# A change to a kernel

A Trainium2 kernel in raw Bass. Each change is traced through the code before it is run; then its result is given, and at the end why.

## The inputs

From the reference program:

~~~python
kernel_name = 'mk_perceiver_d2_seqx_r8_9f3bbb'
~~~

The reference program's inputs, by name, type and shape:

~~~text
x: float32 [8, 32, 256]
ctx_2048: float32 [8, 512, 256]
mask_BxSx4224_bf0: bool [8, 32, 528]
L0_xattn_ln_w: float32 [256]
L0_xattn_ln_b: float32 [256]
L0_xattn_wq: float32 [2048, 256]
L0_xattn_wq_scale: float32 []
L0_xattn_q_in_scale: float32 [256]
L0_xattn_wqx: float32 [2048, 256]
L0_xattn_wqx_scale: float32 []
L0_xattn_qx_in_scale: float32 [256]
L0_xattn_wk: float32 [1024, 256]
L0_xattn_wk_scale: float32 []
L0_xattn_k_in_scale: float32 [256]
L0_xattn_wv: float32 [1024, 256]
L0_xattn_wv_scale: float32 []
L0_xattn_v_in_scale: float32 [256]
L0_xattn_w_kv_x: float32 [2048, 256]
L0_xattn_qln_w: float32 [128]
L0_xattn_qln_b: float32 [128]
L0_xattn_kln_w: float32 [128]
L0_xattn_kln_b: float32 [128]
L0_xattn_qxln_w: float32 [128]
L0_xattn_qxln_b: float32 [128]
L0_xattn_kxln_w: float32 [128]
L0_xattn_kxln_b: float32 [128]
L0_xattn_wproj: float32 [256, 4096]
L0_xattn_proj_w_scale: float32 []
L0_xattn_proj_in_scale: float32 []
L0_xattn_proj_smooth: float32 [4096]
L0_attn_Wq: float32 [256, 256]
L0_attn_Wk: float32 [256, 256]
L0_attn_Wv: float32 [256, 256]
L0_attn_Wo: float32 [256, 256]
L0_ffn_w_router: float32 [2, 256]
L0_ffn_w_fc: float32 [2, 1024, 256]
L0_ffn_w_proj: float32 [2, 256, 1024]
L1_xattn_wq: float32 [256, 256]
L1_xattn_wk: float32 [256, 256]
L1_xattn_wv: float32 [256, 256]
L1_xattn_wo: float32 [256, 256]
L1_attn_x_q: float32 [1, 1, 256]
L1_attn_x_k: float32 [1, 1, 256]
L1_attn_x_v: float32 [1, 1, 256]
L1_attn_Wq: float32 [256, 256]
L1_attn_Wk: float32 [256, 256]
L1_attn_Wv: float32 [256, 256]
L1_attn_emb0: float32 [1, 1, 256]
L1_attn_emb1: float32 [1, 1, 256]
L1_ffn_router_weight: float32 [64, 256]
L1_ffn_gate_up_proj: float32 [64, 256, 192]
L1_ffn_down_proj: float32 [64, 96, 256]
~~~

## The kernel

This version passes the check below. Parts that the changes do not touch are left out, as marked.

~~~python
from contextlib import ExitStack
import concourse.bass as bass
from concourse import mybir
from concourse.alu_op_type import AluOpType as ALU
F32 = mybir.dt.float32
F32R = mybir.dt.float32r
BF16 = mybir.dt.bfloat16
I16 = mybir.dt.int16
I32 = mybir.dt.int32
ACT = mybir.ActivationFunctionType
X = mybir.AxisListType.X
P = 128
NB, S, D = 8, 32, 256
TB = P // S
NT = NB * S // P
CC = D // P
KV = 512
KT = KV // P
HD, NH, NG = 128, 16, 8
# ... lines 20 to 27 left out
SCHMITT = 0.001
ME, MI, MK, CAP = 64, 96, 8, 128
MC = ME * MI // P
SLOTS = 6
VEC = {}
# ... lines 33 to 39 left out
QX, K_, V_, Q_ = range(4)
# ... lines 41 to 43 left out
    def step(ins):
        done[0] += 1
        ins.then_inc(sem, 1)
        eng.wait_ge(sem, done[0])
    return step
def program(nc, A, out, stages):
    ctx = ExitStack()
    with ctx:
# ... lines 52 to 59 left out
        ctx_slots, ctx_slots_r = sb2("ctx_slots", [P, 4096])
# ... lines 61 to 67 left out
        work, work_r = sb2("work", [P, 5120])
# ... lines 69 to 72 left out
        part = sb("part", [P, NT, D])
# ... lines 74 to 79 left out
        ident = sb("ident", [P, P])
# ... lines 81 to 98 left out
        krs = sb("krs", [P, NB * KT * NG])
        ktmp = sb("ktmp", [P, NB * KT * NG])
# ... lines 101 to 112 left out
        ps = ctx.enter_context(nc.psum_tensor("ps", [P, 8, 512], F32))
# ... lines 114 to 135 left out
        cat_core, cat_x = qxT, qT
# ... lines 137 to 141 left out
        prob = work[:, 0:2048].rearrange("p (n o) -> p n o", n=4)
# ... lines 143 to 157 left out
        wpj = ctx_slots[:, 0:4096].rearrange("p (n o) -> p n o", o=D)
# ... lines 159 to 163 left out
        ctxN_all = [w16[:, :].rearrange("p (b k d) -> p b k d", b=TB, k=KT),
                    kvx[:, 0:4096].rearrange("p (b k d) -> p b k d", b=TB, k=KT)]
# ... lines 166 to 169 left out
        pDT = work[:, 2560:3584].rearrange("p (t k q) -> p t k q", t=NT, k=KT)
# ... lines 171 to 173 left out
        we = qx_r[:, 2048:3584].rearrange("p (w c o) -> p w c o", w=3, c=CC)
        emb = qx_r[:, 3584:4096].rearrange("p (w o) -> p w o", w=2)
        xx = work[:, 0:512].rearrange("p (n s) -> p n s", s=S)
        mix = work[:, 512:2048].rearrange("p (w c t) -> p w c t", w=3, c=CC)
        hold = work[:, 2048:3072]
        seen = work[:, 3072:4096]
        bits = work[:, 4096:4608].bitcast(BF16).rearrange("p (w j t) -> p w j t", w=2, j=2)
        bitf = work[:, 0:1024]
# ... lines 182 to 188 stand in the diff
        w_parts = qo_r[:, :].rearrange("p (m n) -> p m n", m=2)[:, :, 0:(SLOTS - 1) * 768] \
            .rearrange("p m (n o) -> p m n o", o=768)
        w_parts5 = w16_r[:, 0:1536].rearrange("p (m o) -> p m o", m=2)
# ... lines 192 to 211 left out
        def vcol(name, c=0, n=1):
            at = VEC[name][0] + c
            return vec[:, at:at + n]
        ld_x, ld_vec, ld_wkx, ld_wqx, ld_wkv, ld_wq, ld_wp1, ld_wp2 = (
# ... lines 216 to 226 left out
        ct_high, tile_high, tile_low, wp_high, wp_low = (
            sem(n) for n in ("ct_high", "tile_high", "tile_low", "wp_high", "wp_low"))
        k_done, k_summed, k_rs = sem("k_done"), sem("k_summed"), sem("k_rs")
# ... lines 230 to 234 left out
        core_done, cat_y, cat_done = sem("core_done"), sem("cat_y"), sem("cat_done")
        half1_done, half1_copied, half2_done = sem("half1_done"), sem("half1_copied"), sem("half2_done")
        ld_norm_sel, sel_rounded, kt_done, kt_copied = sem("ld_norm_sel"), sem("sel_rounded"), sem("kt_done"), sem("kt_copied")
# ... lines 238 to 240 left out
        qb_high, qb_low, kb_high, kb_low, nb_high, nb_low, xt_high = (
            sem(n) for n in ("qb_high", "qb_low", "kb_high", "kb_low", "nb_high", "nb_low", "xt_high"))
# ... lines 243 to 254 left out
        e_mixed, eq_done, ev_exp, e_bits, ev_ready, es_done, es_shift, es_exp, e_blocks, eo_done = (
            sem("e_" + n) for n in ("mixed", "q_done", "v_exp", "bits", "v_ready", "s_done", "s_shift", "s_exp",
# ... lines 257 to 263 left out
        x_ready = sem("x_ready")
        block = ctx.enter_context(nc.Block())
        UNITS = [(w, T, j) for w, n in ((QX, 4), (K_, 2), (V_, 2), (Q_, 4)) for j in range(n) for T in range(NT)]
        NORMED = [u for u in UNITS if u[0] != V_]
        FILL = [("key", i) for i in range(32)] + [x for i in range(16) for x in (("qp", i), ("key", 32 + i))]
# ... lines 269 to 281 stand in the diff
                     ps[m * 32:(m + 1) * 32, B_BANKS[n], m * P:(m + 1) * P]) for m in range(4)]
        def normed_no(n):
            return NORMED.index(UNITS[n])
# ... lines 285 to 287 left out
        def _(sp):
# ... lines 289 to 291 left out
            sp.dma_start(ident[:, :], A["ident"]).then_inc(ld_vec, 16)
# ... lines 293 to 315 left out
            sp.dma_start(wproj, A["wproj"][:, 0:NH, :]).then_inc(ld_wp1, 16)
# ... lines 317 to 320 left out
            sp.dma_start(w8[0:NB * NG, :], A["norm_sel"]).then_inc(ld_norm_sel, 16)
            load_ctxT(10)
            sp.dma_start(kv_r[:, :], A["wb"]).then_inc(ld_wb, 16)
            sp.wait_ge(half1_done, 1)
            sp.dma_start(wproj, A["wproj"][:, NH:2 * NH, :]).then_inc(ld_wp2, 16)
# ... lines 326 to 334 left out
            sp.wait_ge(vx_done, NG)
# ... lines 336 to 351 left out
            sp.wait_ge(x_ready, stages)
# ... lines 353 to 355 left out
        def _(pool):
# ... lines 357 to 364 left out
            def tile_low_part(t):
                pool.wait_ge(tile_high, t + 1)
                at = ctxT[:, (t // KT) % 2, :, (t % KT) * P:(t % KT + 1) * P]
                nc.gpsimd.tensor_tensor(ctx_lo[:, (t // KT) % 2, :, (t % KT) * P:(t % KT + 1) * P], at,
                                        ctx_hi[:, t % 4, :, :], ALU.subtract).then_inc(tile_low, 1)
# ... lines 370 to 372 left out
                tiles_ahead(f, tile_low_part)
            for f in range(6, FIRST_FILL):
                tiles_ahead(f, tile_low_part)
# ... lines 376 to 382 stand in the diff
            def round_cat(n, dst):
                pool.wait_ge(cat_y, n + 1)
                step(nc.gpsimd.tensor_tensor(s32[:, n % 2, :], ybf[:, n % 2, :], tbf[:, n % 2, :], ALU.add))
                i0, i1 = s32[:, n % 2, :], tbf[:, n % 2, :]
                if dst.shape[1] == 4:
                    i0 = i0.rearrange("p (h t) -> p h t", h=4)
                    i1 = i1.rearrange("p (h t) -> p h t", h=4)
                else:
# ... lines 391 to 397 stand in the diff
                T, gp = n // 4, n % 4
                round_cat(n, cat_core[:, 4 * gp:4 * gp + 4, T * P:(T + 1) * P])
                for f in range(CORE_FILL[n], CORE_FILL[n + 1]):
                    tiles_ahead(f, tile_low_part)
            def values_low(b):
                pool.wait_ge(nb_high, b + 1)
                nc.gpsimd.tensor_tensor(ctxN_low[:, b % 2], ctxN[:, b % 2], ctxN_high[:, b % 2],
                                        ALU.subtract).then_inc(nb_low, 1)
            for b in range(NB):
                for p in range(4):
# ... lines 408 to 410 left out
                    nc.gpsimd.tensor_scalar(prob[:, p, :], prob[:, p, :], xinv[:, p:p + 1], None,
# ... lines 412 to 414 left out
            for g in range(NG):
# ... lines 416 to 418 left out
            def weights_low(n, i):
                pool.wait_ge(w_high, i * SLOTS + (n + 1))
                nc.gpsimd.tensor_tensor(w_part(1, n), slots[n], w_part(0, n), ALU.subtract).then_inc(w_low, 1)
# ... lines 422 to 430 left out
        def _(act):
            act.wait_ge(ld_vec, 16 * 2)
            for n in range(4):
                act.wait_ge(cn_done, n + 1)
                nc.scalar.activation(wc[:, 2 * n:2 * n + 2, :].rearrange("p g c -> p (g c)"), ps[:, n, :],
                                     ACT.Copy).then_inc(cn_copied, 1)
            act.wait_ge(h_turned, 1)
            for c in range(CC):
                nc.scalar.activation(hT[:, c, :], ps[:, 7, c * 256:(c + 1) * 256], ACT.Identity,
                                     bias=vcol("ln_b", c), scale=vcol("ln_w", c)).then_inc(h_copied, 1)
            for n in range(4):
                act.wait_ge(ct_done, n + 1)
                c, half = n // 2, n % 2
                nc.scalar.activation(wcT_hi[:, c, half * 512:(half + 1) * 512], ps[:, 4 + n % 2 if n < 2 else n - 2, :],
                                     ACT.Copy).then_inc(ct_high, 1)
            def tile_high_part(t):
                act.wait_ge(ld_ctxT[(t // KT) % 2], 16 * (t // KT // 2 + 1))
                if t >= 4:
                    act.wait_ge(k_done, 2 * (t - 3))
                nc.scalar.activation(ctx_hi[:, t % 4, :, :], ctxT[:, (t // KT) % 2, :, (t % KT) * P:(t % KT + 1) * P],
                                     ACT.Copy).then_inc(tile_high, 1)
            def weights_high_part(n):
# ... lines 453 to 461 left out
                for c in range(CC):
                    last = nc.scalar.activation(w_hi[w == Q_][:, n % 2, c], wt[:, c, j * 512:(j + 1) * 512], ACT.Copy,
                                                scale=vcol("sc_qx", w * CC + c))
                last.then_inc(wp_high, 1)
            def fill(f):
                tiles_ahead(f, tile_high_part)
                kind, i = FILL[f]
                if kind == "key":
                    act.wait_ge(k_done, i + 1)
                    b, k = i // 8, i % 8
                    for h in range(4):
                        col = kss[:, k // 2, b, (k % 2) * 4 + h:(k % 2) * 4 + h + 1]
                        at = ps[:, f % 2, h * HD:(h + 1) * HD]
                        last = nc.scalar.activation(at, at, ACT.Square, accum_out=col)
                    last.then_inc(k_summed, 1)
                else:
                    g, c = i // 2, i % 2
                    act.wait_ge(qp_done, i + 1)
                    dst = qp[:, c, :, g * 64:(g + 1) * 64].rearrange("p b (h s) -> p h b s", h=HQ)
                    nc.scalar.activation(dst, ps[:, f % 2, :].rearrange("p (h b s) -> p h b s", h=HQ, b=NB),
                                         ACT.Copy).then_inc(qp_copied, 1)
            for t in range(TILE_LEAD):
                tile_high_part(t)
            for f in range(6):
                fill(f)
            for n in range(2):
                weights_high_part(n)
            for f in range(6, FIRST_FILL):
                fill(f)
            act.wait_ge(rsc_ready, 1)
            def turned(m):
                w, T, j = NORMED[m]
                act.wait_ge(qn_turned, m + 1)
                dst, scale, bias = {QX: (qxT, axw[:, 0:1], axw[:, 1:2]),
                                    K_: (kT, vcol("kln_w"), vcol("kln_b")),
                                    Q_: (qT, vcol("qln_w"), vcol("qln_b"))}[w]
                nc.scalar.activation(dst[:, 4 * j:4 * j + 4, T * P:(T + 1) * P],
                                     ps[:, 6 + m % 2, :].rearrange("p (h t) -> p h t", h=4),
                                     ACT.Identity, bias=bias, scale=scale).then_inc(qn_copied, 1)
            m = 0
            for n, (w, T, j) in enumerate(UNITS):
                if n % 2 == 0 and 2 <= n // 2 + 1 < len(UNITS) // 2:
                    weights_high_part(n // 2 + 1)
                if w == V_:
                    act.wait_ge(proj_done, n + 1)
                    nc.scalar.activation(vv[:, T, j * 512:(j + 1) * 512], ps[:, 2 + n % 4, :], ACT.Copy,
                                         scale=vcol("ws", V_)).then_inc(v_copied, 1)
                if n >= 4 and UNITS[n - 4][0] != V_:
                    turned(m)
                    m += 1
# ... lines 512 to 525 stand in the diff
            def queries_high(b):
                if b == 0:
                    act.wait_ge(qp_copied, 16)
                    act.wait_ge(s_done, NT)
                if b >= 2:
                    act.wait_ge(xs_done, 4 * (b - 1))
                nc.scalar.activation(q_high[:, b % 2], qp[:, :, b, :], ACT.Copy).then_inc(qb_high, 1)
            def keys_high(b):
# ... lines 534 to 536 left out
                nc.scalar.activation(ctxT_high[:, b % 2], ctxT[:, b % 2], ACT.Copy).then_inc(kb_high, 1)
            def values_high(b):
                act.wait_ge(ld_ctxN[b % 2], 16 * (b // 2 + 1))
                nc.scalar.activation(ctxN_high[:, b % 2], ctxN[:, b % 2], ACT.Copy).then_inc(nb_high, 1)
            def turned_high(b, p):
                act.wait_ge(xt_done, 4 * b + p + 1)
# ... lines 543 to 549 stand in the diff
            nc.scalar.activation(w8_r[0:NB * NG, :], w8[0:NB * NG, :], ACT.Copy).then_inc(sel_rounded, 1)
            act.wait_ge(kt_done, 1)
            nc.scalar.activation(krT[0], ps[0:NB * NG, 4, :], ACT.Copy).then_inc(kt_copied, 1)
            def r_copy(b, p):
# ... lines 554 to 556 left out
                nc.scalar.activation(rsb[:, p % 2, :], ps[:, 4, :], ACT.Copy).then_inc(xr_copied, 1)
            def x_exp(b, p):
# ... lines 559 to 561 left out
                nc.scalar.activation(prob[:, p, :], ps[:, p, :], ACT.Exp, bias=xnm[:, p:p + 1], scale=SM,
                                     accum_out=xsum[:, p:p + 1]).then_inc(xs_exp, 1)
            def x_out(b):
                act.wait_ge(xo_done, b + 1)
                nc.scalar.activation(qp[:, 0, b, :], ps[:, 6, :], ACT.Copy).then_inc(xo_copied, 1)
# ... lines 567 to 592 left out
            for n in range(2):
                act.wait_ge(bq_done, n + 1)
                nc.scalar.activation(qkB[:, 0, 2 * n:2 * n + 2, :].rearrange("p j t -> p (j t)"), ps[:, n, :],
                                     ACT.Copy).then_inc(bq_copied, 1)
            for T in range(NT):
                act.wait_ge(bs_shift, T + 1)
                nc.scalar.activation(sB[:, T], sB[:, T], ACT.Exp, scale=AH ** -0.5).then_inc(bs_exp, 1)
                act.wait_ge(bv_done, T + 1)
                nc.scalar.activation(vB[:, T, :], ps[:, T, :], ACT.Copy).then_inc(bv_copied, 1)
# ... lines 602 to 611 left out
            for n in range(2 * FU):
# ... lines 613 to 615 left out
                nc.scalar.activation(halfC[:, n % 4, :], ps[:, n % 4, :], ACT.Copy, scale=0.5).then_inc(ch_half, 1)
                if n == 0:
                    act.wait_ge(cl_shift, 1)
                    nc.scalar.activation(c2[:, 1], c2[:, 0], ACT.Exp).then_inc(cl_exp, 1)
# ... lines 620 to 624 left out
            nc.scalar.activation(qD[:, :, :].rearrange("p c t -> p (c t)"), ps[:, 0, :], ACT.Copy).then_inc(dq_copied, 1)
            for T in range(NT):
                act.wait_ge(ds_max, T + 1)
                nc.scalar.activation(pD[:, T, :], ps[:, 3 + T, :], ACT.Exp, bias=xnm[:, T:T + 1], scale=D ** -0.5,
                                     accum_out=xsum[:, T:T + 1])
                nc.scalar.activation(pDn[:, T, :], ps[:, 5 - 4 * T, 0:S], ACT.Exp, bias=xnm[:, T:T + 1],
                                     scale=D ** -0.5, accum_out=xsum[:, 2 + T:3 + T]).then_inc(ds_exp, 1)
            act.wait_ge(dv_done, 1)
            nc.scalar.activation(vD[:, :, :].rearrange("p t o -> p (t o)"), ps[:, 2, :], ACT.Copy).then_inc(dv_copied, 1)
            for T in range(NT):
                act.wait_ge(dt_done, T + 1)
                nc.scalar.activation(pDT[:, T, :, :].rearrange("p k q -> p (k q)"), ps[:, 6 + T, :],
                                     ACT.Copy).then_inc(dt_copied, 1)
# ... lines 638 to 645 stand in the diff
                if not first:
                    act.wait_ge(dn_done, i * SLOTS + (n + 1 - SLOTS))
                nc.scalar.activation(w_part(0, n), slots[n], ACT.Copy).then_inc(w_high, 1)
            for n in range(3):
                weights_high(n, 0, first=True)
            act.wait_ge(es_shift, 1)
            nc.scalar.activation(work[:, 1536:1792], work[:, 1536:1792], ACT.Exp).then_inc(es_exp, 1)
            copy_h(5)
            act.wait_ge(h_copied, 2 + 5)
            nc.scalar.activation(hT_parts[:, 0, :, :], hT[:, :, :], ACT.Copy).then_inc(h_high, 1)
            act.wait_ge(fl_shift, 1)
            nc.scalar.activation(work[:, 0:128], work[:, 0:128], ACT.Exp).then_inc(fl_exp, 1)
            def hidden(n, i, first=False, split=True):
# ... lines 659 to 667 left out
                nc.scalar.activation(hw_parts[:, 0, n % 3, :], hwF[:, n % 2, :], ACT.Copy).then_inc(hw_high, 1)
# ... lines 669 to 676 left out
        def _(dve):
            step = steps(dve, dve_step)
            def rsqrt(y, v, tmp, done=None):
                step(nc.vector.tensor_scalar(y.bitcast(I32), v.bitcast(I32), -0.5, float(0x5f3759df), ALU.mult, ALU.add))
                for i in range(3):
                    step(nc.vector.tensor_tensor(tmp, y, y, ALU.mult))
                    step(nc.vector.scalar_tensor_tensor(out=tmp, in0=tmp, scalar=-0.5, in1=v, op0=ALU.mult, op1=ALU.mult))
                    last = nc.vector.scalar_tensor_tensor(out=y, in0=tmp, scalar=1.5, in1=y, op0=ALU.add, op1=ALU.mult)
# ... lines 685 to 688 left out
            def layer_norm(n, src, dst):
# ... lines 690 to 695 left out
                nc.vector.tensor_scalar(ve[:, :], mv[:, :, 1], EPS, None, ALU.add).then_inc(ln_ve, 1)
# ... lines 697 to 713 left out
            for n in range(4):
                dve.wait_ge(ct_high, n + 1)
                c, half = n // 2, n % 2
                nc.vector.tensor_tensor(wcT_lo[c][:, half * 512:(half + 1) * 512], ps[:, 4 + n % 2 if n < 2 else n - 2, :],
                                        wcT_hi[:, c, half * 512:(half + 1) * 512], ALU.subtract).then_inc(ct_copied, 1)
# ... lines 719 to 730 left out
            nc.vector.tensor_tensor(work_r[:, 2048:4096], sq, tq, ALU.subtract).then_inc(xq_ready, 1)
# ... lines 732 to 774 left out
            for T in range(NT):
# ... lines 776 to 779 left out
                if T == 0:
                    dve.wait_ge(qn_turned, len(NORMED))
                step(nc.vector.tensor_reduce(m16, sv, X, ALU.max))
                nc.vector.tensor_tensor(pv, sv, m16.unsqueeze(2).broadcast_to([P, NH, S]),
                                        ALU.subtract).then_inc(s_shift, 1)
            for T in range(NT):
# ... lines 786 to 788 left out
                step(nc.vector.tensor_reduce(ssum[:, n16], pv, X, ALU.add))
                step(nc.vector.reciprocal(sinv[:, n16], ssum[:, n16]))
                step(nc.vector.tensor_tensor(pv, pv, sinv[:, n16].unsqueeze(2).broadcast_to([P, NH, S]), ALU.mult))
                for b in range(TB):
                    r = slice(b * S, (b + 1) * S)
                    last = nc.vector.transpose(ptb[r, T * NH:(T + 1) * NH, r], selfp[r, T, :]
                                               .rearrange("p (h t) -> p h t", h=NH))
                last.then_inc(s_blocks, 1)
            def clip_cat(n, src, scale, shape):
                if n >= 2:
                    dve.wait_ge(cat_done, n - 1)
                step(nc.vector.tensor_tensor(s32[:, n % 2, :].rearrange(*shape[:1], **shape[1]), src, scale, ALU.mult))
# ... lines 801 to 805 left out
            for n in range(8):
                T, gp = n // 4, n % 4
                dve.wait_ge(core_done, n + 1)
                clip_cat(n, ps[:, 4 + n % 4, :].rearrange("p (h t) -> p h t", h=4),
                         rsm[:, 4 * gp:4 * gp + 4].unsqueeze(2).broadcast_to([P, 4, P]),
                         ("p (h t) -> p h t", dict(h=4)))
            def queries_low(b):
                dve.wait_ge(qb_high, b + 1)
                nc.vector.tensor_tensor(q_low[:, :, b, :], qp[:, :, b, :], q_high[:, b % 2],
                                        ALU.subtract).then_inc(qb_low, 1)
            def keys_low(b):
# ... lines 817 to 828 stand in the diff
                dve.wait_ge(xs_exp, n + 1)
                nc.vector.reciprocal(xinv[:, n % 4:n % 4 + 1], xsum[:, n % 4:n % 4 + 1]).then_inc(xs_inv, 1)
            def turned_copy(n):
# ... lines 832 to 838 stand in the diff
                nc.vector.tensor_copy(qp[:, 1, b, :], ps[:, 7, :]).then_inc(xo_copied, 1)
            for b in range(NB):
                for p in range(4):
# ... lines 842 to 844 left out
                    step(nc.vector.tensor_tensor_reduce(out=ps[:, p, :], in0=ps[:, p, :], in1=rsb[:, p % 2, :],
                                                        scale=1.0, scalar=-3.0e38, op0=ALU.mult, op1=ALU.max,
# ... lines 847 to 849 left out
                    if b + 1 < NB and p == 0:
                        queries_low(b + 1)
# ... lines 852 to 854 left out
                        turned_copy(n - 4)
                    if b + 1 < NB and p == 0:
                        keys_low(b + 1)
# ... lines 858 to 867 stand in the diff
            x_out(NB - 1)
            for g in range(NG):
                dve.wait_ge(vx_done, g + 1)
                clip_cat(8 + g, ps[:, g % 4, :].rearrange("p (b h s) -> p h b s", b=NB, h=HQ),
                         rsm[:, NH + 2 * g:NH + 2 * g + 2].unsqueeze(2).unsqueeze(3).broadcast_to([P, HQ, NB, S]),
                         ("p (h b s) -> p h b s", dict(h=HQ, b=NB)))
            dve.wait_ge(half2_done, 1)
            for T in range(NT):
                step(nc.vector.tensor_tensor(part[:, T, :], part[:, T, :], ps[:, 6 + T, 0:D], ALU.add))
                last = nc.vector.scalar_tensor_tensor(out=x[:, T, :], in0=part[:, T, :], scalar=osc[:, 0:1],
                                                      in1=x[:, T, :], op0=ALU.mult, op1=ALU.add)
            last.then_inc(x_ready, 1)
            dve.wait_ge(x_ready, 1)
            def softmax_shift(scores, dst, rows, mask, done):
                m, n = dst.shape[1], dst.shape[2]
                step(nc.vector.tensor_tensor(dst, scores, mask.unsqueeze(1).unsqueeze(1).broadcast_to([P, m, n, S]),
                                             ALU.add))
                top = rows.rearrange("p (m n) -> p m n", m=m)
                step(nc.vector.tensor_reduce(top, dst, X, ALU.max))
                nc.vector.tensor_tensor(dst, dst, top.unsqueeze(3).broadcast_to([P, m, n, S]),
                                        ALU.subtract).then_inc(done, 1)
            def softmax_blocks(e, rows, inv, done):
                m, n = e.shape[1], e.shape[2]
                tot = rows.rearrange("p (m n) -> p m n", m=m)
                step(nc.vector.tensor_reduce(tot, e, X, ALU.add))
                step(nc.vector.reciprocal(inv, rows))
                step(nc.vector.tensor_tensor(e, e, inv.rearrange("p (m n) -> p m n", m=m).unsqueeze(3)
                                             .broadcast_to([P, m, n, S]), ALU.mult))
# ... lines 896 to 899 left out
            def add_to_x(src, n):
                for T in range(NT):
                    last = nc.vector.tensor_tensor(x[:, T, :], x[:, T, :], src[:, T * D:(T + 1) * D], ALU.add)
                last.then_inc(x_ready, 1)
                dve.wait_ge(x_ready, n)
# ... lines 905 to 911 left out
            for T in range(NT):
                dve.wait_ge(bs_done, T + 1)
                nc.vector.tensor_tensor(sB[:, T].rearrange("p (j m) t -> p m j t", m=4),
                                        ps[:, 4 * T:4 * T + 4, 0:4 * S].rearrange("p m (j t) -> p m j t", t=S),
                                        causal[:, :].unsqueeze(1).unsqueeze(1).broadcast_to([P, 4, 4, S]),
                                        ALU.add).then_inc(bs_read, 1)
# ... lines 918 to 920 left out
                nc.vector.tensor_tensor(sB[:, T], sB[:, T], top.unsqueeze(2).broadcast_to([P, NH, S]),
                                        ALU.subtract).then_inc(bs_shift, 1)
# ... lines 923 to 941 left out
            last.then_inc(x_ready, 1)
            dve.wait_ge(x_ready, 2)
# ... lines 944 to 949 left out
            nc.vector.tensor_tensor(lg, logits, top.unsqueeze(2).broadcast_to([P, NT, FE]),
                                    ALU.subtract).then_inc(cl_shift, 1)
# ... lines 952 to 972 left out
            nc.vector.nop().then_inc(x_ready, 1)
# ... lines 974 to 976 left out
            for T in range(NT):
# ... lines 978 to 981 left out
                nc.vector.tensor_scalar(xnm[:, T:T + 1], xmx[:, T:T + 1], -(D ** -0.5), None, ALU.mult) \
                    .then_inc(ds_max, 1)
            for T in range(NT):
                dve.wait_ge(ds_exp, T + 1)
                for b in range(TB):
                    r = slice(b * S, (b + 1) * S)
                    last = nc.vector.transpose(ptb[r, T, r], pDn[r, T, :])
                last.then_inc(d_blocks, 1)
            step(nc.vector.tensor_tensor(xmx[:, 0:2], xsum[:, 0:2], xsum[:, 2:4], ALU.add))
            step(nc.vector.reciprocal(xinv[:, 0:2], xmx[:, 0:2]))
            dve.wait_ge(do_done, NT)
            for T in range(NT):
                nc.vector.tensor_scalar(oD[:, T, :], ps[:, 0, T * D:(T + 1) * D], xinv[:, T:T + 1], None,
                                        ALU.mult).then_inc(do_norm, 1)
            dve.wait_ge(dx_done, 1)
            add_to_x(ps[:, 2, :], 4)
            layer_norm(5, x, hn).then_inc(ln_out, 1)
            dve.wait_ge(h_copied, 2 + 4)
# ... lines 1000 to 1024 stand in the diff
            dve.wait_ge(es_exp, 1)
# ... lines 1026 to 1036 stand in the diff
                                    ALU.subtract).then_inc(h_low, 1)
            dve.wait_ge(fl_done, 1)
            logits = ps[:, 6, 0:NT * ME].rearrange("p (t e) -> p t e", t=NT)
            step(nc.vector.tensor_reduce(smx[:, 0:2], logits, X, ALU.max))
            nc.vector.tensor_tensor(prF, logits, smx[:, 0:2].unsqueeze(2).broadcast_to([P, NT, ME]),
                                    ALU.subtract).then_inc(fl_shift, 1)
            dve.wait_ge(fl_exp, 1)
            step(nc.vector.tensor_reduce(ssum[:, 0:2], prF, X, ALU.add))
            step(nc.vector.reciprocal(sinv[:, 0:2], ssum[:, 0:2]))
            step(nc.vector.tensor_tensor(prF, prF, sinv[:, 0:2].unsqueeze(2).broadcast_to([P, NT, ME]), ALU.mult))
# ... lines 1047 to 1053 left out
            step(nc.vector.tensor_reduce(ssum[:, 2:4], top8, X, ALU.add))
            step(nc.vector.reciprocal(sinv[:, 2:4], ssum[:, 2:4]))
# ... lines 1056 to 1070 left out
            nc.vector.tensor_tensor(wpB[0:ME, :], r1F[0:ME, :], midF[0:ME, :], ALU.subtract).then_inc(f_parts, 1)
            def hidden_low(n, i, first=False):
# ... lines 1073 to 1075 left out
                nc.vector.tensor_tensor(hw_parts[:, 1, n % 3, :], hwF[:, n % 2, :], hw_parts[:, 0, n % 3, :],
                                        ALU.subtract).then_inc(hw_low, 1)
            def weigh(n, i, first=False):
                at = i * SLOTS + (n + 1)
                dve.wait_ge(silu_done, at)
# ... lines 1081 to 1084 left out
                dve.wait_ge(t1_done, at)
                dve.wait_ge(wt_done, at)
# ... lines 1087 to 1102 left out
            last.then_inc(x_ready, 1)
        @block.tensor
        def _(pe):
# ... lines 1106 to 1130 left out
            def fill(f):
                if f >= 2:
                    kind, i = FILL[f - 2]
                    pe.wait_ge(k_summed if kind == "key" else qp_copied, i + 1)
                kind, i = FILL[f]
                if kind == "key":
                    b, k = i // 8, i % 8
                    pe.wait_ge(tile_low, i // 2 + 1)
                    cols = slice((k % 2) * 512, (k % 2 + 1) * 512)
                    for at, (tp, wp) in enumerate(PARTS):
                        for c in range(CC):
                            tile = ctx_lo[:, b % 2, c, (k // 2) * P:(k // 2 + 1) * P] if tp else ctx_hi[:, i // 2 % 4, c, :]
                            last = mm(ps[:, f % 2, :], tile, wcT_lo[c][:, cols] if wp else wcT_hi[:, c, cols],
                                      start=(at == 0 and c == 0), stop=(at == 2 and c == CC - 1))
                    last.then_inc(k_done, 1)
                else:
                    g, c = i // 2, i % 2
                    pe.wait_ge(qn_copied, 8)
                    mm(ps[:, f % 2, :], wc[:, g, c * P:(c + 1) * P], qxT[:, 2 * g:2 * g + 2, :], start=True,
                       stop=True).then_inc(qp_done, 1)
            pe.wait_ge(ct_copied, 4)
            pe.wait_ge(cn_copied, 4)
            for f in range(FIRST_FILL):
                fill(f)
            pe.wait_ge(xq_ready, 1)
            def turn_heads(m):
# ... lines 1157 to 1159 left out
                for h in range(4):
                    last = nc.tensor.transpose(ps[:, 6 + m % 2, h * P:(h + 1) * P], qn[:, m % 4, h * HD:(h + 1) * HD],
                                               ident[:, :])
                last.then_inc(qn_turned, 1)
            m = 0
            for n, (w, T, j) in enumerate(UNITS):
# ... lines 1166 to 1178 left out
                if n >= 4 and UNITS[n - 4][0] != V_:
                    turn_heads(m)
                    m += 1
# ... lines 1182 to 1190 stand in the diff
            for T in range(NT):
                for h in range(NH):
                    for b in range(TB):
                        tok = slice(T * P + b * S, T * P + (b + 1) * S)
# ... lines 1195 to 1201 stand in the diff
                if gp == 0:
                    pe.wait_ge(s_blocks, T + 1)
                if n >= 4:
                    pe.wait_ge(cat_y, n - 3)
                for i in range(2):
                    g = 2 * gp + i
                    last = mm(ps[:, 4 + n % 4, i * 256:(i + 1) * 256], vv[:, T, g * HD:(g + 1) * HD],
                              ptb[:, T * NH + 2 * g:T * NH + 2 * g + 2, :], start=True, stop=True)
                last.then_inc(core_done, 1)
                for f in range(CORE_FILL[n], CORE_FILL[n + 1]):
                    fill(f)
            def project(h, cat, done=None):
                for T in range(NT):
                    last = mm(ps[:, 6 + T, 0:D], cat[:, h, T * P:(T + 1) * P], wproj[:, h, :],
                              start=(h == 0), stop=(h == NH - 1))
                if h == NH - 1:
                    last.then_inc(done, 1)
# ... lines 1219 to 1222 left out
            def x_scores(b, p):
# ... lines 1224 to 1226 left out
                for c in range(CC):
                    queries = (q_high[:, b % 2, c, p * P:(p + 1) * P], q_low[:, c, b, p * P:(p + 1) * P])
                    keys = (ctxT_high[:, b % 2, c, :], ctx_lo[:, b % 2, c, :])
                    for at, (qpart, kpart) in enumerate(PARTS):
                        last = mm(ps[:, p, :], queries[qpart], keys[kpart], start=(c == 0 and at == 0),
                                  stop=(c == CC - 1 and at == 2))
                last.then_inc(xs_done, 1)
            def x_norms(b, p):
                n = 4 * b + p
                if n:
                    pe.wait_ge(xr_copied, n)
                mm(ps[:, 4, :], norm_sel[:, n, :], krT[0], start=True, stop=False)
                mm(ps[:, 4, :], norm_sel[:, n, :], krT[1], start=False, stop=True).then_inc(xr_done, 1)
# ... lines 1240 to 1249 stand in the diff
                pe.wait_ge(xt_copied, 4 * (b + 1))
                pe.wait_ge(nb_low, b + 1)
                if b:
                    pe.wait_ge(xo_copied, 2 * b)
                for c in range(CC):
                    for k in range(KT):
                        values = [v[:, b % 2, k, c * P:(c + 1) * P] for v in (ctxN_high, ctxN_low)]
                        for at, (vpart, ppart) in enumerate(PARTS):
# ... lines 1258 to 1263 stand in the diff
                if b == 1:
# ... lines 1265 to 1290 stand in the diff
            x_outputs(NB - 1)
            pe.wait_ge(xo_copied, 2 * NB)
            pe.wait_ge(ld_masks, 16 * 5)
            pe.wait_ge(ld_wp2, 16)
            for g in range(NG + 3):
                if g < NG:
# ... lines 1297 to 1302 left out
                if g >= 3:
                    pe.wait_ge(cat_done, 8 + g - 2)
                    if g == 3:
                        pe.wait_ge(xo_copied, 2 * NB)
                    for h in (2 * (g - 3), 2 * (g - 3) + 1):
                        project(h, cat_x, half2_done)
            def turn(src, bank, done):
                for c in range(CC):
                    for T in range(NT):
                        last = nc.tensor.transpose(ps[:, bank, c * 256 + T * P:c * 256 + (T + 1) * P],
                                                   src[:, T, c * P:(c + 1) * P], ident[:, :])
# ... lines 1314 to 1320 left out
            def tokens(bank, src, wt, done):
                for T in range(NT):
                    for c in range(CC):
                        last = mm(ps[:, bank, T * D:(T + 1) * D], src[:, c, T * P:(T + 1) * P], wt[:, c, :],
                                  start=(c == 0), stop=(c == CC - 1))
                last.then_inc(done, 1)
# ... lines 1327 to 1395 left out
            for T in range(NT):
# ... lines 1397 to 1401 left out
                for b in range(TB):
                    tok = slice(T * P + b * S, T * P + (b + 1) * S)
# ... lines 1404 to 1407 left out
            tokens(2, hT, wd[:, 2], dv_done)
            for T in range(NT):
                pe.wait_ge(ds_exp, T + 1)
                for k in range(KT):
                    last = nc.tensor.transpose(ps[:, 6 + T, k * P:(k + 1) * P], pD[:, T, k * P:(k + 1) * P], ident[:, :])
                last.then_inc(dt_done, 1)
            pe.wait_ge(dv_copied, 1)
            for T in range(NT):
# ... lines 1416 to 1419 left out
                mm(ps[:, 0, T * D:(T + 1) * D], ptb[:, T, :], vD[:, T, :], start=True, stop=False, skip_group_check=True)
                for k in range(KT):
                    for b in range(TB):
                        last = mm(ps[b * S:(b + 1) * S, 0, T * D:(T + 1) * D], pDT[:, T, k, b * S:(b + 1) * S],
                                  ctxN_all[T][:, b, k, :], start=False, stop=(k == KT - 1),
                                  tile_position=(0, b * S), skip_group_check=True)
                last.then_inc(do_done, 1)
            pe.wait_ge(do_norm, 2)
            turn(oD, 1, dot_done)
            pe.wait_ge(dot_copied, 1)
# ... lines 1430 to 1441 stand in the diff
                    for b in range(TB):
                        tok = slice(T * P + b * S, T * P + (b + 1) * S)
                        last = mm(ps[b * S:(b + 1) * S, 3 + m, T * 64 + j * S:T * 64 + (j + 1) * S],
                                  bits[m * RB:(m + 1) * RB, 0, j, tok], bits[m * RB:(m + 1) * RB, 1, j, tok],
# ... lines 1446 to 1448 left out
            pe.wait_ge(ev_ready, 1)
            for T in range(NT):
                for h in range(RH):
                    m, j = h % 2, h // 2
                    last = mm(ps[:, 5, T * D + h * RB:T * D + (h + 1) * RB], ptb[:, m * 4 + T * 2 + j, :],
                              vE[:, T, h * RB:(h + 1) * RB], start=True, stop=True)
# ... lines 1455 to 1462 left out
            def gate_up(n, i):
                pe.wait_ge(w_low, i * SLOTS + (n + 1))
                for half in range(2):
                    for at, (wp, hp) in enumerate(PARTS):
# ... lines 1467 to 1483 left out
            def token_weights(n, i):
                at = i * SLOTS + n
# ... lines 1486 to 1496 left out
            def step(n, i, first=False, last_turn=False):
                if not (last_turn and n + 2 >= SLOTS):
                    m, j = (n + 2) % SLOTS, i + (n + 2) // SLOTS
                    pe.wait_ge(hw_done, i * SLOTS + (n + 1))
                    gate_up(m, j)
                    token_weights(m, j)
                down(n, i, first=first and n == 0, last_one=last_turn and n == SLOTS - 1)
# ... lines 1504 to 1581 left out
~~~

## The check

Each version is built for the chip and then run in the instruction-level simulator with its race detector on. The run must end, and the outputs must be finite and agree with the reference within bounds. A version can fail by a data race, a semaphore race, a deadlock, NaN or inf, wrong values, a read of memory that it has not written, or a refusal by the build. The simulator fills memory that was never written with NaN and refuses most reads of bytes that still belong to an earlier tile. The race detector takes semaphore waits and drains, with what follows from them, as order. Queue order serves between TensorE's matmuls and transposes, except in the row-tile case below; on another engine it does not order a compute instruction's write after an earlier compute instruction's read, whatever the distance. It also counts as data races, when nothing orders them, two engines on one PSUM bank and 32-partition quadrant, reads included; two matmuls from different row tiles of one tiling mode into one bank and quadrant; and two Pool instructions in which different Q7 cores both read or both write the same 16 partitions, the cores being counted from each operand's start partition. A wait on an engine's compute instruction covers its earlier compute instructions. Most reads of SBUF or PSUM bytes last written under another tensor's name are refused, padding included.

## Change 1, to the kernel above

~~~diff
--- before.py
+++ after.py
@@ -182,7 +182,8 @@
         vE = work[:, 1024:1536].rearrange("p (t o) -> p t o", t=NT)
         sE = work[:, 1536:1792].rearrange("p (m n t) -> p m n t", m=2, t=S)
         y1 = work[:, 2048:2560].rearrange("p (t o) -> p t o", t=NT)
-        y0 = work[:, 2560:3072].rearrange("p (t o) -> p t o", t=NT)
+        xe = work[:, 4608:5120].rearrange("p (t o) -> p t o", t=NT)
+        e10 = work[:, 1792:2048]
         sel = kv_r[:, 0:3072].bitcast(I16)
         sel_bf = kv_r[:, 0:3072].bitcast(BF16)
         slots = [kvx[:, n * 768:(n + 1) * 768] for n in range(SLOTS)]
@@ -269,13 +270,15 @@
         FILL += [("key", i) for i in range(48, 8 * NB)]
         FIRST_FILL = 10
         AFTER = [FIRST_FILL + 2 * (n + 1) for n in range(len(UNITS))]
-        CORE_FILL = [AFTER[-1] + 10 + n for n in (0, 1, 2, 3, 4, 6, 8, 10, 12)]
+        CORE_FILL = [AFTER[-1] + 12 + n for n in (0, 1, 2, 3, 4, 5, 6, 8, 10)]
         TILE_LEAD = 3
         def tiles_ahead(f, split):
             kind, i = FILL[f]
             if kind == "key" and i % 2 == 0 and i // 2 + TILE_LEAD < NB * KT:
                 split(i // 2 + TILE_LEAD)
         B_BANKS = (2, 3, 4, 5, 6, 7, 2, 3)
+        def turn_bank(n):
+            return 5 if n < 4 * (NB - 1) else n % 4
         def diagonal(n):
             T, j = n // 4, n % 4
             return [(atBT[m * 32:(m + 1) * 32, j, T * P:(T + 1) * P],
@@ -376,7 +379,7 @@
             for n in range(len(UNITS)):
                 for f in range(AFTER[n] - 2, AFTER[n]):
                     tiles_ahead(f, tile_low_part)
-            for f in range(AFTER[-1], AFTER[-1] + 2):
+            for f in range(AFTER[-1], AFTER[-1] + 4):
                 tiles_ahead(f, tile_low_part)
             pool.wait_ge(proj_done, len(UNITS))
             nc.gpsimd.memset(w8[:, :], 0.0).then_inc(ptb_zero, 1)
@@ -391,7 +394,7 @@
                     i0 = i0.rearrange("p (h t) -> p h t", h=2)
                     i1 = i1.rearrange("p (h t) -> p h t", h=2)
                 nc.gpsimd.tensor_tensor(dst, i0, i1, ALU.subtract).then_inc(cat_done, 1)
-            for f in range(AFTER[-1] + 2, CORE_FILL[0]):
+            for f in range(AFTER[-1] + 4, CORE_FILL[0]):
                 tiles_ahead(f, tile_low_part)
             pool.wait_ge(qp_done, 16)
             for n in range(8):
@@ -512,14 +515,17 @@
                 for f in range(AFTER[n] - 2, AFTER[n]):
                     fill(f)
             while m < len(NORMED):
+                if m == len(NORMED) - 2:
+                    for f in range(AFTER[-1], AFTER[-1] + 2):
+                        fill(f)
                 turned(m)
                 m += 1
-            for f in range(AFTER[-1], AFTER[-1] + 2):
+            for f in range(AFTER[-1] + 2, AFTER[-1] + 4):
                 fill(f)
             for T in range(NT):
                 act.wait_ge(s_shift, T + 1)
                 nc.scalar.activation(selfp[:, T, :], selfp[:, T, :], ACT.Exp, scale=SM).then_inc(s_exp, 1)
-                for f in range(AFTER[-1] + 2 + 4 * T, AFTER[-1] + 6 + 4 * T):
+                for f in range(AFTER[-1] + 4 + 4 * T, AFTER[-1] + 8 + 4 * T):
                     fill(f)
             for f in range(AFTER[-1] + 10, len(FILL)):
                 fill(f)
@@ -543,7 +549,8 @@
                 if b:
                     act.wait_ge(xo_done, b)
                 nc.scalar.activation(pT_parts[0][:, :, p * P:(p + 1) * P],
-                                     ps[:, 5, :].rearrange("p (k q) -> p k q", k=KT), ACT.Copy).then_inc(xt_high, 1)
+                                     ps[:, turn_bank(4 * b + p), :].rearrange("p (k q) -> p k q", k=KT),
+                                     ACT.Copy).then_inc(xt_high, 1)
             queries_high(0)
             keys_high(0)
             act.wait_ge(ld_norm_sel, 16)
@@ -638,8 +645,8 @@
             act.wait_ge(dot_done, 1)
             nc.scalar.activation(oDT[:, :, :].rearrange("p c t -> p (c t)"), ps[:, 1, :], ACT.Copy).then_inc(dot_copied, 1)
             copy_h(4)
-            act.wait_ge(eq_done, 3)
-            nc.scalar.activation(vE[:, :, :].rearrange("p t o -> p (t o)"), ps[:, 2, :], ACT.Exp, scale=-1.0) \
+            act.wait_ge(eq_done, 1)
+            nc.scalar.activation(vE[:, :, :].rearrange("p t o -> p (t o)"), ps[:, 2, :], ACT.Tanh, scale=0.5) \
                 .then_inc(ev_exp, 1)
             def weights_high(n, i, first=False):
                 act.wait_ge(ld_slot[n], (i + 1) * 16)
@@ -817,12 +824,15 @@
                 dve.wait_ge(kb_high, b + 1)
                 nc.vector.tensor_tensor(ctx_lo[:, b % 2], ctxT[:, b % 2], ctxT_high[:, b % 2],
                                         ALU.subtract).then_inc(kb_low, 1)
-            queries_low(0)
-            keys_low(0)
             dve.wait_ge(k_summed, 8 * NB)
             kv = kss[:, :, :, :].rearrange("p k b g -> p (k b g)")
             step(nc.vector.tensor_scalar(kv, kv, 1.0 / HD, EPS, ALU.mult, ALU.add))
             rsqrt(krs[:, :], kv, ktmp[:, :], k_rs)
+            queries_low(0)
+            keys_low(0)
+            dve.wait_ge(half1_done, 1)
+            for T in range(NT):
+                nc.vector.tensor_copy(part[:, T, :], ps[:, 6 + T, 0:D]).then_inc(half1_copied, 1)
             dve.wait_ge(kt_copied, 1)
             nc.vector.tensor_tensor(krT[1], ps[0:NB * NG, 4, :], krT[0], ALU.subtract).then_inc(kt_copied, 1)
             def sum_inverse(n):
@@ -832,7 +842,7 @@
                 p = n % 4
                 dve.wait_ge(xt_high, n + 1)
                 nc.vector.tensor_tensor(pT_parts[1][:, :, p * P:(p + 1) * P],
-                                        ps[:, 5, :].rearrange("p (k q) -> p k q", k=KT),
+                                        ps[:, turn_bank(n), :].rearrange("p (k q) -> p k q", k=KT),
                                         pT_parts[0][:, :, p * P:(p + 1) * P], ALU.subtract).then_inc(xt_copied, 1)
             def x_out(b):
                 dve.wait_ge(xo_done, b + 1)
@@ -858,10 +868,6 @@
                     if p:
                         sum_inverse(n - 1)
                 sum_inverse(4 * b + 3)
-                if b == 0:
-                    dve.wait_ge(half1_done, 1)
-                    for T in range(NT):
-                        nc.vector.tensor_copy(part[:, T, :], ps[:, 6 + T, 0:D]).then_inc(half1_copied, 1)
             x_out(NB - 2)
             for p in range(4):
                 turned_copy(4 * (NB - 1) + p)
@@ -1000,25 +1006,28 @@
             hv = hT[:, :, :].rearrange("p c (b s) -> p (c b) s", s=S)
             nc.vector.tensor_scalar(xx[:, :, 0:1], hv[:, :, 0:1], -1.0, None, ALU.mult)
             step(nc.vector.tensor_tensor(xx[:, :, 1:S], hv[:, :, 0:S - 1], hv[:, :, 1:S], ALU.subtract))
-            for w in range(3):
+            for w in (2, 0, 1):
                 for c in range(CC):
                     last = nc.vector.scalar_tensor_tensor(out=mix[:, w, c, :], in0=work[:, c * 256:(c + 1) * 256],
                                                           scalar=vcol("xmix", w * CC + c), in1=hT[:, c, :],
                                                           op0=ALU.mult, op1=ALU.add)
                 last.then_inc(e_mixed, 1)
-            dve.wait_ge(eq_done, 3)
+            nc.vector.tensor_tensor(xe, x[:, :, :], emb[:, 0, :].unsqueeze(1).broadcast_to([P, NT, D]), ALU.add)
+            nc.vector.tensor_tensor(e10, emb[:, 1, :], emb[:, 0, :], ALU.subtract)
+            nc.vector.memset(hold.rearrange("p (n s) -> p n s", s=S)[:, :, 0:1], 0.0)
             for w in range(2):
-                nc.vector.tensor_scalar(hold[:, w * 512:(w + 1) * 512], ps[:, w, :], -SCHMITT, None, ALU.is_ge)
-                last = nc.vector.tensor_scalar(seen[:, w * 512:(w + 1) * 512], ps[:, w, :], SCHMITT, None, ALU.is_gt)
-            step(last)
-            step(nc.vector.memset(hold.rearrange("p (n s) -> p n s", s=S)[:, :, 0:1], 0.0))
-            step(nc.vector.tensor_tensor_scan(bitf, hold, seen, 0.0, ALU.min, ALU.max))
-            nc.vector.tensor_scalar(bits.rearrange("p w j t -> p (w j t)"), bitf, 2.0, -1.0, ALU.mult,
-                                    ALU.add).then_inc(e_bits, 1)
+                dve.wait_ge(eq_done, 2 + w)
+                at = slice(w * 512, (w + 1) * 512)
+                nc.vector.tensor_scalar(hold[:, at].rearrange("p (n s) -> p n s", s=S)[:, :, 1:S],
+                                        ps[:, w, :].rearrange("p (n s) -> p n s", s=S)[:, :, 1:S], -SCHMITT, None,
+                                        ALU.is_ge)
+                step(nc.vector.tensor_scalar(seen[:, at], ps[:, w, :], SCHMITT, None, ALU.is_gt))
+                step(nc.vector.tensor_tensor_scan(bitf[:, at], hold[:, at], seen[:, at], 0.0, ALU.min, ALU.max))
+                nc.vector.tensor_scalar(bits[:, w, :, :].rearrange("p j t -> p (j t)"), bitf[:, at], 2.0, -1.0,
+                                        ALU.mult, ALU.add).then_inc(e_bits, 1)
             dve.wait_ge(ev_exp, 1)
             vf = vE[:, :, :].rearrange("p t o -> p (t o)")
-            step(nc.vector.tensor_scalar(vf, vf, 1.0, None, ALU.add))
-            nc.vector.reciprocal(vf, vf).then_inc(ev_ready, 1)
+            nc.vector.tensor_scalar(vf, vf, 0.5, 0.5, ALU.mult, ALU.add).then_inc(ev_ready, 1)
             dve.wait_ge(es_done, 1)
             softmax_shift(ps[:, 3:5, 0:128].rearrange("p m (n t) -> p m n t", t=S), sE, smx[:, 0:8], causal[:, :],
                           es_shift)
@@ -1026,11 +1035,9 @@
             softmax_blocks(sE, ssum[:, 0:8], sinv[:, 0:8], e_blocks)
             dve.wait_ge(eo_done, 1)
             xo = ps[:, 5, :].rearrange("p (t o) -> p t o", t=NT)
-            step(nc.vector.tensor_scalar(y0, xo, -1.0, 1.0, ALU.mult, ALU.add))
-            nc.vector.tensor_tensor(y0, y0, emb[:, 0, :].unsqueeze(1).broadcast_to([P, NT, D]), ALU.mult)
-            step(nc.vector.tensor_tensor(y1, xo, emb[:, 1, :].unsqueeze(1).broadcast_to([P, NT, D]), ALU.mult))
-            step(nc.vector.tensor_tensor(y1, y1, y0, ALU.add))
-            add_to_x(y1.rearrange("p t o -> p (t o)"), 5)
+            step(nc.vector.tensor_tensor(y1, xo, e10.unsqueeze(1).broadcast_to([P, NT, D]), ALU.mult))
+            nc.vector.tensor_tensor(x[:, :, :], xe, y1, ALU.add).then_inc(x_ready, 1)
+            dve.wait_ge(x_ready, 5)
             layer_norm(6, x, hn).then_inc(ln_out, 1)
             dve.wait_ge(h_high, 1)
             nc.vector.tensor_tensor(hT_parts[:, 1, :, :], hT[:, :, :], hT_parts[:, 0, :, :],
@@ -1182,9 +1189,12 @@
                 for f in range(AFTER[n] - 2, AFTER[n]):
                     fill(f)
             while m < len(NORMED):
+                if m == len(NORMED) - 2:
+                    for f in range(AFTER[-1], AFTER[-1] + 2):
+                        fill(f)
                 turn_heads(m)
                 m += 1
-            for f in range(AFTER[-1], AFTER[-1] + 2):
+            for f in range(AFTER[-1] + 2, AFTER[-1] + 4):
                 fill(f)
             pe.wait_ge(qn_copied, len(NORMED))
             pe.wait_ge(v_copied, 4)
@@ -1195,7 +1205,7 @@
                         last = mm(ps[b * S:(b + 1) * S, 2 + T, h * S:(h + 1) * S], qT[:, h, tok], kT[:, h // HQ, tok],
                                   start=True, stop=True, tile_position=(0, b * S))
                 last.then_inc(s_done, 1)
-            for f in range(AFTER[-1] + 2, AFTER[-1] + 10):
+            for f in range(AFTER[-1] + 4, AFTER[-1] + 12):
                 fill(f)
             for n in range(8):
                 T, gp = n // 4, n % 4
@@ -1240,10 +1250,10 @@
             def x_turn(b, p):
                 n = 4 * b + p
                 pe.wait_ge(xs_norm, n + 1)
-                if n:
+                if 0 < n < 4 * (NB - 1):
                     pe.wait_ge(xt_copied, n)
                 for k in range(KT):
-                    last = nc.tensor.transpose(ps[:, 5, k * P:(k + 1) * P], prob[:, p, k * P:(k + 1) * P],
+                    last = nc.tensor.transpose(ps[:, turn_bank(n), k * P:(k + 1) * P], prob[:, p, k * P:(k + 1) * P],
                                                ident[:, :])
                 last.then_inc(xt_done, 1)
             def x_outputs(b):
@@ -1258,6 +1268,15 @@
                             last = mm(ps[:, 6 + c, :], values[vpart], pT_parts[ppart][:, k, :],
                                       start=(k == 0 and at == 0), stop=(k == KT - 1 and at == 2))
                 last.then_inc(xo_done, 1)
+            pe.wait_ge(ld_wp1, 16)
+            pe.wait_ge(cat_done, 8)
+            for h in range(NH):
+                project(h, cat_core, half1_done)
+            pe.wait_ge(k_rs, 1)
+            for k in range(KT):
+                last = nc.tensor.transpose(ps[0:NB * NG, 4, k * P:(k + 1) * P],
+                                           krs[:, k * NB * NG:(k + 1) * NB * NG], ident[:, :])
+            last.then_inc(kt_done, 1)
             for b in range(NB):
                 pe.wait_ge(qb_low, b + 1)
                 pe.wait_ge(kb_low, b + 1)
@@ -1265,26 +1284,14 @@
                     pe.wait_ge(half1_copied, 2)
                 for p in range(4):
                     x_scores(b, p)
+                    if b == 0 and p == 0:
+                        pe.wait_ge(kt_copied, 2)
+                        pe.wait_ge(sel_rounded, 1)
+                    x_norms(b, p)
+                    if b > 1 and p == 0:
+                        x_outputs(b - 2)
                     if b:
-                        x_norms(b, p)
-                        if b > 1 and p == 0:
-                            x_outputs(b - 2)
                         x_turn(b - 1, p)
-                if b:
-                    continue
-                pe.wait_ge(ld_wp1, 16)
-                pe.wait_ge(cat_done, 8)
-                for h in range(NH):
-                    project(h, cat_core, half1_done)
-                pe.wait_ge(k_rs, 1)
-                for k in range(KT):
-                    last = nc.tensor.transpose(ps[0:NB * NG, 4, k * P:(k + 1) * P],
-                                               krs[:, k * NB * NG:(k + 1) * NB * NG], ident[:, :])
-                last.then_inc(kt_done, 1)
-                pe.wait_ge(kt_copied, 2)
-                pe.wait_ge(sel_rounded, 1)
-                for p in range(4):
-                    x_norms(0, p)
             x_outputs(NB - 2)
             for p in range(4):
                 x_turn(NB - 1, p)
@@ -1430,12 +1437,12 @@
             tokens(2, oDT, wd[:, 3], dx_done)
             turn_h(4, hn, 7)
             pe.wait_ge(e_mixed, 1)
+            tokens(2, mix[:, 2], we[:, 2], eq_done)
+            pe.wait_ge(e_mixed, 2)
             features(0, we[:, 0], mix[:, 0], (0, 1), eq_done)
-            pe.wait_ge(e_mixed, 2)
+            pe.wait_ge(e_mixed, 3)
             features(1, we[:, 1], mix[:, 1], (0, 1), eq_done)
-            pe.wait_ge(e_mixed, 3)
-            tokens(2, mix[:, 2], we[:, 2], eq_done)
-            pe.wait_ge(e_bits, 1)
+            pe.wait_ge(e_bits, 2)
             for T in range(NT):
                 for h in range(RH):
                     m, j = h % 2, h // 2
~~~

### Trace

1. The hunks, in order.
 - Aliases: `y0` goes; `xe = work[:, 4608:5120]` and `e10 = work[:, 1792:2048]` come.
 - `CORE_FILL` base and offsets; new `turn_bank(n)` (bank 5, or `n % 4` for the last batch).
 - Pool: tile-low ranges become `AFTER[-1]..+4` and `+4..CORE_FILL[0]`.
 - ACT: two fills move before the last two `turned`; later ranges shift by 2, the final range does not.
 - ACT `turned_high`: bank from `turn_bank`. ACT `vE`: waits `eq_done` 1, Tanh.
 - DVE: `queries_low(0)`, `keys_low(0)` come after the rsqrt; the half1 copies into `part` move before `kt_copied`; `turned_copy` uses `turn_bank`.
 - DVE expert block: mix order (2, 0, 1), early `xe`/`e10`, scan per half, `e_bits` twice, sigmoid from tanh, shorter tail.
 - PE: fills shifted; `x_turn` bank; project and `krs` transposes before the batch loop; `x_norms` for every batch; `eq_done` order with tokens first; `e_bits` 2.

2. Fill counts. `UNITS` has (4+2+2+4)*2 = 24 entries, so `AFTER[-1]` = 10 + 48 = 58. `FILL` has 32 + 32 + 16 = 80. `CORE_FILL` = 70, 71, 72, 73, 74, 75, 76, 78, 80. PE runs 58-59, 60-61, 62-69 (`AFTER[-1] + 4` to `+ 12`), then 70-79: each once. Pool runs 58-61, then 62-69, then 70-79: each once.

3. ACT fills. Before the change: 58-59, then T=0 60-63, T=1 64-67, then `range(AFTER[-1] + 10, len(FILL))` = 68-79. After it: 58-59, 60-61, T=0 62-65, T=1 `range(AFTER[-1] + 8, AFTER[-1] + 12)` = 66-69. The last range is a context line and still begins at 68. Does ACT therefore run `fill(68)` and `fill(69)` twice? It does; nothing printed skips them.

4. What the second `fill(68)` does. `FILL[68]` is key 48 + (68-64) = 52. `tiles_ahead(68, ...)` has 52 even and 26 + 3 = 29 < 32, so `tile_high_part(29)` runs again: it waits `k_done >= 52` (already met), writes `ctx_hi[:, 1]` and raises `tile_high` once more. Pool's `tile_low_part(29)` reads `ctx_hi[:, 29 % 4]` after `tile_high >= 30`, met by the first writing. Does ACT wait for that read before writing again? ACT's waits are `k_done` 54 from the first `fill(69)`, which concerns tile 26 and needs `tile_low` 27 only. `tile_low` 30 is not implied. A write against an unordered Pool read follows.

5. The bank in the same repeat. First `fill(68)` ends with `k_summed` = 53, first `fill(69)` with 54. PE `fill(70)` is key 54 and waits `k_summed >= 53`, so it may write `ps[:, 0, :]` as soon as the first square is over. The repeated `fill(68)` waits `k_done >= 53`, already true, and squares `ps[:, 0, ...]` in place. TensorE writes and ScalarE reads and writes bank 0 with no order between them. The Trainium skill (PSUM page) says that two engines on one bank and quadrant collide, whatever the address. This is a second race. Values also suffer: a sum of fourth powers or of another key goes into the `kss` column of key 52.

6. Does the repeat stop the run first? The extra increments only raise `tile_high` and `k_summed`, and the waits are `wait_ge`; they are met earlier, not later. PE, Pool and DVE (`k_summed, 8 * NB` = 64, final count 66) all proceed. The early passes widen the race: `tile_low_part(30)` waits 31, which the repeated tile 29 supplies. No hang from this. The increments come from one engine, in its order, so the failure is in the data accesses.

7. Expert block, `e10`. `mix` is `work[:, 512:2048]`, w-step 512, so `mix[:, 2, 1]` is 1536+256 = 1792 to 2048, exactly `e10`. DVE makes `mix[:, 2]` first and raises `e_mixed` to 1; PE then runs `tokens(2, mix[:, 2], we[:, 2], eq_done)`. DVE goes on through w = 0, 1, `xe`, and writes `e10` with no wait on `eq_done`; its first such wait, `eq_done, 2 + w`, stands after. A DVE write races PE's read of the second half of the contraction.

8. Expert block, `vE`. `vE` is `work[:, 1024:1536]`, which is `mix[:, 1]`. ACT now waits only `eq_done >= 1`, that is the tokens product. `features(1, we[:, 1], mix[:, 1], ...)` reads these bytes later, after `e_mixed` 3, and DVE may still be writing them. The old wait was 3, which covered all reads. This is a further race, and wrong values with it.

9. The rest of that block. `bitf[:, 0:512]` covers `xx`, whose reads are DVE's own mixing and are followed by a raised `e_mixed` that PE waited on before `eq_done` 2, so the wait covers them. `bitf[:, 512:1024]` covers `mix[:, 0]` and is written after `eq_done` 3. The `hold` column memset and the sliced compares touch disjoint bytes; `step` on the `seen` compare waits for the earlier DVE work before the scan. `xe` at 4608:5120 lies past `bits` (ends 4608) and inside 5120.

10. Cross attention. PE's `project` waits `cat_done` 8 and `half1_done` feeds the DVE copies; `kt_done` waits `k_rs`, which DVE raises before `queries_low(0)`. DVE then waits `half1_done`, raised before PE's wait on `qb_low`. No cycle shows. `turn_bank` gives 28-31 the banks 0-3. `prob` is filled from those banks by the exponentials before `xs_norm`, so `x_turn`'s wait covers the ACT reads there. The wait inside `x_norms`, on `xr_copied`, is printed; the ACT loop order is left out.

11. Weighing. The first fault met in time is the doubled ACT `fill(68)`: its writes to `ctx_hi` and to PSUM bank 0 have no order with Pool's read and PE's `fill(70)`. It is present on every schedule as a missing order. The `e10` and `vE` overlaps with `mix` come later and are of the same kind. Wrong values would follow, but the detector meets the accesses first. The forecast is a data race.

Verdict before the run: it fails with a data race (chance of passing: 2 in 100).

### Result

The version failed with a data race.

~~~text
RaceCondition: Single-core race (core 0)
READ(ctx_slots) without proper synchronization with prior op WRITE(ctx_slots_r) which is Pool instruction #39, but this READ is only synchronized with Pool instructions through #36.
Prior Instruction I-276 :  PL TensorTensor wait:S[tile_high]>=30 out=[dt.float32r@ctx_slots_r_set+1152:[[4096, 128], [512, 2], [1, 128]]] in=[dt.float32@ctx_slots_set+1152:[[4096, 128], [512, 2], [1, 128]], dt.float32r@work_r_set+4352:[[5120, 128], [1, 256]]] op=AluOpType.subtract  update:S[tile_low]++1
Current Instruction I-999 : ACT Activation wait:S[k_done]>=52 out=[dt.float32r@work_r_set+4352:[[5120, 128], [1, 256]]] in=[dt.float32@ctx_slots_set+1152:[[4096, 128], [512, 2], [1, 128]], 0, 1, 0] func=ActivationFunctionType.Copy  update:S[tile_high]++1
~~~

## Trying a fix

Steps 3 and 4 found this fault: I-999 is the repeated `tile_high_part(29)` on ACT, waiting `k_done` 52, against Pool #39, `tile_low_part(29)` behind `tile_high` 30, on `work_r` at 4352. The final ACT range must begin at 70. Steps 7 and 8 name the same slip twice more, `e10` and `vE`, mended too.

~~~diff
--- before.py
+++ after.py
@@ -180,9 +180,9 @@
         bits = work[:, 4096:4608].bitcast(BF16).rearrange("p (w j t) -> p w j t", w=2, j=2)
         bitf = work[:, 0:1024]
-        vE = work[:, 1024:1536].rearrange("p (t o) -> p t o", t=NT)
-        sE = work[:, 1536:1792].rearrange("p (m n t) -> p m n t", m=2, t=S)
+        vE = work[:, 1536:2048].rearrange("p (t o) -> p t o", t=NT)
+        sE = work[:, 1024:1280].rearrange("p (m n t) -> p m n t", m=2, t=S)
         y1 = work[:, 2048:2560].rearrange("p (t o) -> p t o", t=NT)
         xe = work[:, 4608:5120].rearrange("p (t o) -> p t o", t=NT)
-        e10 = work[:, 1792:2048]
+        e10 = work[:, 1280:1536]
         sel = kv_r[:, 0:3072].bitcast(I16)
         sel_bf = kv_r[:, 0:3072].bitcast(BF16)
@@ -528,5 +528,5 @@
                 for f in range(AFTER[-1] + 4 + 4 * T, AFTER[-1] + 8 + 4 * T):
                     fill(f)
-            for f in range(AFTER[-1] + 10, len(FILL)):
+            for f in range(AFTER[-1] + 12, len(FILL)):
                 fill(f)
             def queries_high(b):
@@ -657,5 +657,5 @@
                 weights_high(n, 0, first=True)
             act.wait_ge(es_shift, 1)
-            nc.scalar.activation(work[:, 1536:1792], work[:, 1536:1792], ACT.Exp).then_inc(es_exp, 1)
+            nc.scalar.activation(work[:, 1024:1280], work[:, 1024:1280], ACT.Exp).then_inc(es_exp, 1)
             copy_h(5)
             act.wait_ge(h_copied, 2 + 5)
@@ -1014,5 +1014,4 @@
                 last.then_inc(e_mixed, 1)
             nc.vector.tensor_tensor(xe, x[:, :, :], emb[:, 0, :].unsqueeze(1).broadcast_to([P, NT, D]), ALU.add)
-            nc.vector.tensor_tensor(e10, emb[:, 1, :], emb[:, 0, :], ALU.subtract)
             nc.vector.memset(hold.rearrange("p (n s) -> p n s", s=S)[:, :, 0:1], 0.0)
             for w in range(2):
@@ -1026,4 +1025,5 @@
                 nc.vector.tensor_scalar(bits[:, w, :, :].rearrange("p j t -> p (j t)"), bitf[:, at], 2.0, -1.0,
                                         ALU.mult, ALU.add).then_inc(e_bits, 1)
+            nc.vector.tensor_tensor(e10, emb[:, 1, :], emb[:, 0, :], ALU.subtract)
             dve.wait_ge(ev_exp, 1)
             vf = vE[:, :, :].rearrange("p t o -> p (t o)")
~~~

ACT then runs 58 to 79 once each. `vE` takes the bytes of `mix[:, 2]`, whose reads end by `eq_done` 1, so the early Tanh stays. `sE` and `e10` share those of `mix[:, 1]` and are written after DVE has waited for `eq_done` 3. The risk lies in left-out lines: a fixed offset into `work`, or no order from the load of `emb` to the early `xe`. A pass is likelier than not. Chance of passing: 80 in 100.

The patched version passed the check.

The pass bears out the doubled fills. Moving `vE` and `e10` was not tested alone, and the patched version was not run on a chip. The patch cures the fault. It gives up the early `e10`, now after `eq_done` 3; a buffer outside `mix` could keep it early. "on `work_r` at 4352" is false: the message's conflict is on `ctx_slots` at 1152. "the same slip twice more" is false too: steps 7 and 8 name early writes over parts of `mix` that PE still reads, not a repeated fill. The try guessed that `emb` is loaded in time.

## Why change 1 failed

The deciding rule comes from the stated check and the message: semaphores must order a read after another engine's write. ACT's strongest relevant wait, `k_done` 54, covers `tile_low` 27, tile 26, while the repeat reads tile 29, whose bytes Pool by the message overwrites in place.

Before the change, the T=1 range ended at `AFTER[-1] + 10`, where the last range begins. Each tile was split once, and Pool waited for that one ACT read.

A chip would be harmed: the repeat also squares bank 0 again into key 52's `kss` column, and the PSUM page says that a TensorE write beside a ScalarE access there collides (not run).

The trace in hindsight. Step 3 decided it, by finding `fill(68)` and `fill(69)` doubled; step 4 picked the right instruction pair and the bound `tile_low` 27. It named the `ctx_hi` write against Pool's read; the message reports the same two instructions through `ctxT`, overwritten in place, an alias on left-out lines.

Step 9 is false in "so the wait covers them": `eq_done` 2 implies `e_mixed` 2 only, while the w = 1 mixing, third in (2, 0, 1), still reads `xx`. The `step` on the `seen` compare covers it.

Steps 7 and 8 hold by the code, though no run reported them. The patched version still lays `vE` over `mix[:, 2]` and `e10` over `mix[:, 1]`, but writes each only after PE's reads there have ended. Step 10 rested partly on left-out lines.

To carry over. When fill ranges are shifted on several engines, list every engine's full index sequence, context lines included, and check that each index occurs once; a repeated split step may read a buffer that another engine has since overwritten in place.
